# A change to a kernel

A Trainium2 kernel in raw Bass. Each change is traced through the code before it is run; then its result is given, and at the end why.

## The inputs

The reference program's inputs, by name, type and shape:

~~~text
L0_attn_a_x: float32 [4, 1024, 128]
L0_attn_a_w_in: float32 [128, 128]
L0_attn_a_w_x: float32 [128, 96]
L0_attn_a_w_dt: float32 [64, 128]
L0_attn_a_b_dt: float32 [128]
L0_attn_a_A_log: float32 [128, 16]
L0_attn_a_Dp: float32 [128]
L0_attn_b_w_in: float32 [128, 384]
L0_attn_b_b_in: float32 [384]
L0_attn_b_w_conv: float32 [384, 1, 3]
L0_attn_b_b_conv: float32 [384]
L0_attn_b_w1: float32 [3, 64]
L0_attn_b_b1: float32 [64]
L0_attn_b_w2: float32 [64, 64]
L0_attn_b_b2: float32 [64]
L0_attn_b_w3: float32 [64, 128]
L0_attn_b_filt_bias: float32 [128]
L0_attn_b_w_out: float32 [128, 128]
L0_attn_b_b_out: float32 [128]
L0_ffn_Wr: float32 [128, 8]
L0_ffn_br: float32 [8]
L0_ffn_W1: float32 [8, 128, 128]
L0_ffn_b1: float32 [8, 128]
L0_ffn_W2: float32 [8, 128, 128]
L0_ffn_b2: float32 [8, 128]
~~~

## The kernel

This version passes the check below. Parts that the changes do not touch are left out, as marked.

~~~python
from contextlib import ExitStack
import numpy as np
import concourse.bass as bass
from concourse import mybir
F32 = mybir.dt.float32
BF16 = mybir.dt.bfloat16
I32 = mybir.dt.int32
ALU = mybir.AluOpType
ACT = mybir.ActivationFunctionType
AX = mybir.AxisListType.X
P = 128
BATCH, SEQ, D = 4, 1024, 128
TOKENS = BATCH * SEQ
TILES = TOKENS // P
BT = SEQ // P
HALF = SEQ // 2
HT = HALF // P
# ... lines 18 to 20 left out
GROUPS = D // GROUP
PARTS = 3
QUARTER = 32
QG = QUARTER // GROUP
EXPERTS = 8
# ... lines 26 to 32 left out
NUMBER, FACTOR, SHIFT, GATE = D, D + 1, D + 2, D + 3
WIDE = D + 4
PREPARED = 16 * (2 * BATCH + 3)
C_ID, C_FLIP, C_TRI = 0, P, 2 * P
# ... lines 37 to 58 left out
CREDIT = 2 * GROUPS
class Plan:
# ... lines 61 to 70 left out
    def sem(self, owner, name):
        s = self.dma_sem(name)
        self.owned[owner].append(s)
        return s
    def sems(self, owner, names):
        return [self.sem(owner, n) for n in names.split()]
# ... lines 77 to 83 stand in the diff
                        eng.sem_inc(s, CREDIT)
                    for stage in self.stages[name]:
                        stage(eng)
                {"sync": block.sync, "tensor": block.tensor, "vector": block.vector, "scalar": block.scalar,
                 "gpsimd": block.gpsimd}[name](program)
def need(eng, sem, count):
    eng.wait_ge(sem, count + CREDIT)
def alone(plan, eng, name):
    eng.sem_inc(plan.passed[name], 1)
def bank(ps, i, n=1):
    return ps[:, i * HALF:(i + n) * HALF]
def by_tile(a):
    return a.rearrange("p (i d) -> p i d", d=D)
def build(nc, t):
    with ExitStack() as ctx:
        ps = ctx.enter_context(nc.psum_tensor("ps", [P, 8 * HALF], F32))
        plan = Plan(nc, ctx, ctx)
# ... lines 101 to 108 left out
             "rstd": plan.sb("rstd", [P, 3, TILES]), "shift": plan.sb("shift", [P, 3, TILES]),
# ... lines 110 to 113 left out
        with ExitStack() as early:
            plan.memory = early
            m["prepared"] = plan.dma_sem("prepared")
            m["skip"], m["skip_in"] = plan.sb("skip", [P, 1]), plan.dma_sem("skip_in")
            project(plan, ps, m, t)
            scan(plan, ps, m, t)
            plan.run()
        plan2 = Plan(nc, ctx, ctx, "2")
        mixtures_and_conv(plan2, ps, m, t)
        plan2.run()
def project(plan, ps, m, t):
    x, const = m["x"], m["const"]
    sb = plan.sb
    ident = const[:, C_ID:C_ID + P]
    m["states"] = states = sb("states", [P, GROUPS * SEQ])
    exp_z, sp_all = states[:, GROUPS * SEQ - 2 * TOKENS:GROUPS * SEQ - TOKENS], states[:, GROUPS * SEQ - TOKENS:]
    m["inp"], m["c_rows"], m["u"] = inp, c_rows, u = sb("inp", [P, TOKENS]), sb("c_rows", [P, TOKENS]), sb("u", [P, TOKENS])
    zero = sb("zero", [P, BT * WIDE])
# ... lines 132 to 136 left out
    stats, moments = sb("in_stats", [P, 2, HT, 6]), sb("in_moments", [P, 2, HT, 2])
    spread, rstd = sb("in_spread", [P, 2, HT]), sb("in_rstd", [P, 2, HT])
# ... lines 139 to 152 left out
    zero_made, half_made, rstd_done, rest_done = plan.sems("gpsimd", "zero_made half_made rstd_done rest_done")
    moments_done, xn_ready, z_taken, a_made, sp_done, dtu_done, lo_done, inp_done = plan.sems(
        "vector", "moments_done xn_ready z_taken a_made sp_done dtu_done lo_done inp_done")
    fold_psum, xt_psum, z_psum, u_psum, b_psum, c_psum, q_psum = plan.sems(
        "tensor", "fold_psum xt_psum z_psum u_psum b_psum c_psum q_psum")
    fold_done, xt_ready, abs_done, u_taken, b_taken, c_taken, a_exp, ln_done, hi_done, mid_done = plan.sems(
# ... lines 159 to 191 left out
    def _(pool):
# ... lines 193 to 196 left out
        def remainder(b):
# ... lines 198 to 200 left out
            pool.tensor_tensor(rest[:, :], sp_all[:, bass.ds(b * SEQ, SEQ)], part[:, 0:SEQ], ALU.subtract).then_inc(rest_done, 1)
        def deviation(b):
            for q in range(2):
                need(pool, moments_done, b * 2 + (q + 1))
                pool.tensor_tensor(rstd[:, q, :], spread[:, q, :], m["neg_half"][:, 0:HT], ALU.pow).then_inc(rstd_done, 1)
        deviation(0)
        deviation(1)
        with pool.Fori(1, BATCH - 1) as b:
            for q in range(2):
                need(pool, moments_done, b * 2 + (q + 3))
                pool.tensor_tensor(rstd[:, q, :], spread[:, q, :], m["neg_half"][:, 0:HT], ALU.pow).then_inc(rstd_done, 1)
# ... lines 212 to 215 left out
    def _(act):
# ... lines 217 to 223 left out
        act.copy(w_in_t[:, :], ps[:, 0:D]).then_inc(fold_done, 1)
# ... lines 225 to 227 left out
        act.copy(w_c[:, :], ps[:, 3 * HALF:3 * HALF + P]).then_inc(fold_done, 1)
        need(act, fold_psum, 3)
        act.copy(w_z[:, :], ps[:, 4 * HALF:4 * HALF + D]).then_inc(fold_done, 1)
        def logarithm(b):
            act.drain()
            cols = bass.ds(b * SEQ, SEQ)
            act.activation(exp_z[:, cols], exp_z[:, cols], ACT.Ln, bias=1.0).then_inc(ln_done, 1)
        def first_part(b):
            need(act, sp_done, b + 1)
            need(act, parts_free, b)
            act.copy(part[:, 0:SEQ], sp_all[:, bass.ds(b * SEQ, SEQ)]).then_inc(hi_done, 1)
        def second_part(b):
            need(act, rest_done, b + 1)
            act.copy(part[:, SEQ:2 * SEQ], rest[:, :]).then_inc(mid_done, 1)
        def tokens(b):
            for q in range(2):
                need(act, xt_psum, b * 2 + (q + 1))
                need(act, c_psum, b * 2 + q - 1)
                act.copy(xn_t[:, q, :], bank(ps, q)).then_inc(xt_ready, 1)
        def projections(b, q):
            cols = bass.ds(b * SEQ + q * HALF, HALF)
            need(act, z_psum, b * 2 + (q + 1))
            act.activation(exp_z[:, cols], bank(ps, 2), ACT.Abs, bias=b_dt[:, 0:1]).then_inc(abs_done, 1)
            need(act, u_psum, b * 2 + (q + 1))
            act.copy(u[:, cols], bank(ps, 3)).then_inc(u_taken, 1)
            need(act, b_psum, b * 2 + (q + 1))
            act.copy(inp[:, cols], bank(ps, 4)).then_inc(b_taken, 1)
            need(act, c_psum, b * 2 + (q + 1))
            act.copy(c_rows[:, cols], bank(ps, 5)).then_inc(c_taken, 1)
        def exponential(b):
            cols = bass.ds(b * SEQ, SEQ)
            act.drain()
# ... lines 260 to 285 left out
    def _(dve):
        def statistics_of(b, q):
            for i in range(HT):
                dve.bn_stats(stats[:, q, i, :], x[:, b * BT + q * HT + i, 0:D])
            dve.drain()
            for i in range(HT):
                dve.bn_aggr(moments[:, q, i, :], stats[:, q, i, :])
            dve.drain()
            dve.tensor_scalar(spread[:, q, :], moments[:, q, :, 1], EPS, None, ALU.add).then_inc(moments_done, 1)
        def normalize(b, q):
            need(dve, rstd_done, b * 2 + (q + 1))
            need(dve, xt_psum, b * 2 + q - 1)
            for i in range(HT):
                last = dve.tensor_scalar(xn[:, q, i * D:(i + 1) * D], x[:, b * BT + q * HT + i, 0:D],
                                         moments[:, q, i, 0:1], rstd[:, q, i:i + 1], ALU.subtract, ALU.mult)
            last.then_inc(xn_ready, 1)
        def positive(b, q):
            need(dve, abs_done, b * 2 + (q + 1))
            dve.tensor_scalar(sp_all[:, bass.ds(b * SEQ + q * HALF, HALF)], bank(ps, 2), b_dt[:, 0:1], 0.0,
                              ALU.add, ALU.max).then_inc(z_taken, 1)
        def softplus(b):
            cols = bass.ds(b * SEQ, SEQ)
            dve.drain()
            need(dve, ln_done, b + 1)
            dve.tensor_tensor(sp_all[:, cols], sp_all[:, cols], exp_z[:, cols], ALU.add).then_inc(sp_done, 1)
        def step_times_u(b):
            cols = bass.ds(b * SEQ, SEQ)
            dve.drain()
            need(dve, q_psum, b)
            need(dve, u_taken, b * 2 + 2)
            dve.scalar_tensor_tensor(out=dtu[:, :], in0=sp_all[:, cols], scalar=DT_MIN / (DT_MAX - DT_MIN), in1=u[:, cols],
                                     op0=ALU.add, op1=ALU.mult).then_inc(dtu_done, 1)
# ... lines 318 to 320 left out
        def input_rows(b):
            cols = bass.ds(b * SEQ, SEQ)
            need(dve, q_psum, b + 1)
            dve.tensor_tensor(inp[:, cols], inp[:, cols], bank(ps, 6, 2), ALU.mult).then_inc(inp_done, 1)
# ... lines 325 to 344 left out
        dve.drain()
        rep = a_neg[:, :].rearrange("p (n o) -> p n o", o=1).broadcast_to([P, STATES, GROUP])
        dve.tensor_scalar(a_range[:, :].rearrange("p (n j) -> p n j", j=GROUP), rep, DT_MAX - DT_MIN, None,
                          ALU.mult).then_inc(a_made, 1)
# ... lines 349 to 367 left out
    def _(pe):
        pe.wait_ge(ident_in, 16)
        pe.wait_ge(weights_in, 16 * 4)
        pe.transpose(ps[:, 0:D], w_in[:, :], ident).then_inc(fold_psum, 1)
# ... lines 372 to 380 left out
        def transpose(b, q):
            need(pe, xn_ready, b * 2 + (q + 1))
            need(pe, xt_ready, b * 2 + q - 1)
            for i in range(HT):
                last = pe.transpose(ps[:, q * HALF + i * P:q * HALF + (i + 1) * P], xn[:, q, i * D:(i + 1) * D], ident)
            last.then_inc(xt_psum, 1)
        def products(b, q):
            need(pe, xt_ready, b * 2 + (q + 1))
            for w, at, full, taken in ((w_z, 2, z_psum, z_taken), (w_in, 3, u_psum, u_taken),
                                       (w_b, 4, b_psum, b_taken), (w_c, 5, c_psum, c_taken)):
                need(pe, taken, b * 2 + q)
                pe.matmul(bank(ps, at), w[:, :], xn_t[:, q, :], start=True, stop=True).then_inc(full, 1)
        def step_products(b):
            need(pe, dtu_done, b + 1)
            need(pe, inp_done, b)
            for q in range(2):
                last = pe.matmul(bank(ps, 6 + q), a_range[:, :], dtu[:, q * HALF:(q + 1) * HALF], start=True, stop=True)
            last.then_inc(q_psum, 1)
# ... lines 399 to 409 left out
            step_products(b - 1)
        for q in range(2):
            products(BATCH - 1, q)
        step_products(BATCH - 2)
# ... lines 414 to 425 stand in the diff
        j -= 1
    return j
def upto(u, on_dve):
    mine = [v for v in range(GROUPS) if (v in ON_DVE) == on_dve]
    return (u // GROUPS) * len(mine) + sum(1 for v in mine if v <= u % GROUPS)
def scan(plan, ps, m, t):
    x, const, u_all = m["x"], m["const"], m["u"]
    inp, c_rows, sel, red, stack = m["inp"], m["c_rows"], m["sel"], m["red"], m["stack"]
    ident = const[:, C_ID:C_ID + P]
    h = m["states"]
    y_t = m["scratch"][:, 0:SEQ]
# ... lines 437 to 444 stand in the diff
    slot = lambda u: bank(ps, 2 * SLOTS[u], 2)
    def need_products(eng, b, u):
        need(eng, prod_dve, b * n_dve + upto(u, True))
        need(eng, prod_pool, b * n_pool + upto(u, False))
    @plan.on("tensor")
    def _(pe):
        def broadcast(b, u):
            need(pe, scanned, b * GROUPS + before(u, lambda v: SLOTS[v] == SLOTS[u]) + 1)
            g = group(u)
            for q in range(2):
                last = pe.matmul(bank(ps, 2 * SLOTS[u] + q), sel[0:PARTS * QUARTER, (g % QG) * P:(g % QG + 1) * P],
                                 stack[:, g // QG, bass.ds(b * SEQ + q * HALF, HALF)], start=True, stop=True)
            last.then_inc(dt_psum, 1)
        def state_sum(b, r, q):
            if r == 0:
                need(pe, x_added, 2 * b + (q - 1))
                pe.matmul(bank(ps, 6 + q), diag[:, :], u_all[:, bass.ds(b * SEQ + q * HALF, HALF)], start=True, stop=False)
            need_products(pe, b, QUARTERS * r + QUARTERS - 1)
            for c in range(QUARTERS):
                last = pe.matmul(ps[c * QUARTER:(c + 1) * QUARTER, (6 + q) * HALF:(7 + q) * HALF],
                                 red[:, r * QUARTER:(r + 1) * QUARTER],
                                 h[:, (QUARTERS * r + c) * SEQ + q * HALF:(QUARTERS * r + c) * SEQ + (q + 1) * HALF],
                                 start=False, stop=r == QG - 1)
# ... lines 468 to 475 stand in the diff
                if not behind and u in m["late"]["tensor"]:
                    m["late"]["tensor"][u]()
                broadcast(b, u)
                r, late = divmod(u - LAG - QUARTERS + 1, QUARTERS)
                if u - LAST_SUM - 2 in (0, 1) and behind:
                    back_to_tokens(b - 1, u - LAST_SUM - 2)
                if late in (0, 1) and (r >= 0 or behind):
                    state_sum(b if r >= 0 else b - 1, r % QG, late)
        need(pe, diag_made, 1)
# ... lines 485 to 494 left out
        for q in range(2):
            back_to_tokens(BATCH - 1, q)
    @plan.on("scalar")
    def _(act):
# ... lines 499 to 504 stand in the diff
                if not behind and u in m["late"]["scalar"]:
                    m["late"]["scalar"][u]()
                need(act, dt_psum, b * GROUPS + (u + 1))
                act.activation(slot(u), slot(u), ACT.Exp, scale=m["scale_p"][:, group(u):group(u) + 1],
# ... lines 509 to 519 stand in the diff
            alone(plan, eng, "gpsimd")
        eng.tensor_tensor(h[:, u * SEQ:(u + 1) * SEQ], h[:, u * SEQ:(u + 1) * SEQ], c_rows[:, bass.ds(b * SEQ, SEQ)],
                          ALU.mult).then_inc(done, 1)
    @plan.on("vector")
# ... lines 524 to 533 stand in the diff
                    m["late"]["vector"][u]()
                need(dve, decay_ready, b * GROUPS + (u + 1))
                need(dve, summed, 2 * (b * QG + ((u - GROUPS) // QUARTERS + 1)))
                dve.tensor_tensor_scan(h[:, u * SEQ:(u + 1) * SEQ], slot(u), inp[:, bass.ds(b * SEQ, SEQ)], 0.0,
# ... lines 538 to 553 stand in the diff
            for u in range(GROUPS):
                if u not in ON_DVE:
                    multiply(pool, prod_pool, b, u)
        for b in range(EARLY_ROWS):
            need(pool, row_moments, b + 1)
            inverse_deviations(pool, m, 0, b).then_inc(row_pow, 1)
def late_memory(plan, m, t):
    sb = plan.sb
    for name, shape, dt in (
            ("w1", [P, EXPERTS, D], F32), ("w2", [P, EXPERTS, D], F32), ("b1", [P, EXPERTS], F32), ("b2", [P, EXPERTS * D], F32),
            ("rx_t", [P, 2, SEQ], F32), ("logit", [P, BT, EXPERTS], F32), ("top", [P, BT], F32), ("below", [P, 2, BT, EXPERTS], F32),
            ("prob", [P, 2, BT, EXPERTS], F32), ("ranked", [P, BT, EXPERTS], F32), ("first", [P, 2, BT], F32),
            ("onehot", [P, 2, BT, EXPERTS], BF16), ("own", [P, EXPERTS], F32), ("prior", [P, 2, EXPERTS], BF16),
            ("total", [P, BT], F32), ("cum", [P, BT, EXPERTS], F32), ("pos", [P, BT], F32), ("offset", [P, BT], F32), ("put", [P, 2, BT], I32),
            ("home", [P, EXPERTS, HT], I32), ("empty", [P, HT], F32), ("rows", [P, 4, HT, WIDE], F32), ("scaled", [P, 2, HALF], F32),
            ("rows_t", [P, 2, HALF], F32), ("hidden", [P, 2, HALF], F32), ("kept", [P, 2, HALF], F32), ("reply", [P, EXPERTS, HALF], F32)):
        m[name] = sb(name, shape, dt)
    m["weights_in"] = plan.dma_sem("e_weights_in")
    m["stored"] = [plan.dma_sem(f"stored{layer}") for layer in range(2)]
# ... lines 573 to 576 left out
def store_rows(sp, m, layer, b):
    sp.dma_start(m["answers"][layer][b * SEQ:(b + 1) * SEQ, :].rearrange("(i p) d -> p i d", p=P),
                 m["x"][:, b * BT:(b + 1) * BT, 0:D]).then_inc(m["stored"][layer], 16)
def statistics(dve, m, use, b, first=0, tiles=BT):
    to = bass.ds(b * BT + first, tiles)
    for i in range(tiles):
        dve.bn_stats(m["stats"][:, first + i, :], m["x"][:, b * BT + first + i, 0:D])
    dve.drain()
    for i in range(tiles):
        dve.bn_aggr(m["moments"][:, first + i, :], m["stats"][:, first + i, :])
    dve.drain()
    dve.tensor_scalar(m["spread"][:, use, to], m["moments"][:, first:first + tiles, 1], EPS, None, ALU.add)
    return dve.tensor_scalar(m["neg_mean"][:, use, to], m["moments"][:, first:first + tiles, 0], -1.0, None, ALU.mult)
def inverse_deviations(pool, m, use, b):
    tiles = slice(b * BT, (b + 1) * BT)
    return pool.tensor_tensor(m["rstd"][:, use, tiles], m["spread"][:, use, tiles], m["neg_half"][:, 0:BT], ALU.pow)
def deviations(pool, m, use, b, chained, count):
    tiles = slice(b * BT, (b + 1) * BT)
    inverse_deviations(pool, m, use, b).then_inc(chained, 1)
    need(pool, chained, count)
    return pool.tensor_tensor(m["shift"][:, use, tiles], m["neg_mean"][:, use, tiles], m["rstd"][:, use, tiles], ALU.mult)
class Router:
    TRANSPOSED, LOGITS, COUNTS = 0, 6, 7
    def __init__(self, plan, ps, m, tr):
        self.plan, self.ps, self.m, self.tr = plan, ps, m, tr
        self.moments, self.centered = plan.sems("vector", "r_moments r_centered")
        self.rstd = plan.sem("gpsimd", "r_rstd")
        self.exp, self.weights = plan.sems("scalar", "r_exp r_weights")
        self.logit_psum, self.count_psum, self.weight_psum = plan.sems("tensor", "r_logit_psum r_count_psum r_weight_psum")
        self.logit_read, self.below, self.hot, self.placed = plan.sems("vector", "r_logit_read r_below r_hot r_placed")
# ... lines 607 to 611 left out
    def center(self, dve):
        m = self.m
        dve.tensor_scalar(m["center"][:, :], m["const"][:, C_ID:C_ID + P], -1.0 / D, None, ALU.add).then_inc(self.centered, 1)
        dve.tensor_scalar(m["x"][:, :, NUMBER], m["const"][:, C_TOKEN:C_TOKEN + TILES], 1.0 - TOKENS, None, ALU.add)
# ... lines 616 to 619 left out
    def take_weights(self, act):
        need(act, self.weight_psum, 1)
        act.copy(self.m["w_r"][:, :], self.ps[:, self.COUNTS * HALF:self.COUNTS * HALF + EXPERTS]).then_inc(self.weights, 1)
# ... lines 623 to 627 left out
    def transpose(self, pe, n, ready=None, count=0):
        b = n % BATCH
        self.tr.transpose(pe, "r", n, self.m["x"][:, b * BT:(b + 1) * BT, 0:D], ready, count)
    def copy(self, act, n):
        need(act, self.logit_psum, n - 1)
        self.tr.copy(act, "r", n, self.m["rx_t"][:, n % 2, :])
    def logits(self, pe, n):
# ... lines 635 to 638 left out
        for i in range(BT):
            last = pe.matmul(self.ps[:, self.LOGITS * HALF + i * EXPERTS:self.LOGITS * HALF + (i + 1) * EXPERTS],
                             self.m["rx_t"][:, n % 2, i * P:(i + 1) * P], self.m["w_r"][:, :], start=True, stop=True)
        last.then_inc(self.logit_psum, 1)
    def choose(self, dve, n):
# ... lines 644 to 650 left out
        dve.tensor_tensor(m["logit"][:, :, :], bank(self.ps, self.LOGITS)[:, 0:BT * EXPERTS].rearrange("p (i e) -> p i e", e=EXPERTS),
                          wide(m["rstd"][:, self.use(n), b * BT:(b + 1) * BT]), ALU.mult).then_inc(self.logit_read, 1)
        dve.drain()
        dve.tensor_tensor(m["logit"][:, :, :], m["logit"][:, :, :], same(m["b_r"][:, :]), ALU.add)
        dve.drain()
        dve.tensor_reduce(m["top"][:, :], m["logit"][:, :, :], AX, ALU.max)
        dve.drain()
        need(dve, self.exp, n - 1)
        dve.tensor_tensor(m["below"][:, q, :, :], m["logit"][:, :, :], wide(m["top"][:, :]), ALU.subtract).then_inc(self.below, 1)
        dve.drain()
        dve.scalar_tensor_tensor(out=m["ranked"][:, :, :], in0=m["below"][:, q, :, :], scalar=0.0, in1=rank,
                                 op0=ALU.is_equal, op1=ALU.mult)
        dve.drain()
        dve.tensor_reduce(m["first"][:, q, :], m["ranked"][:, :, :], AX, ALU.max)
        dve.drain()
        need(dve, self.count_psum, n - 1)
        dve.tensor_tensor(m["onehot"][:, q, :, :], wide(m["first"][:, q, :]), rank, ALU.is_equal).then_inc(self.hot, 1)
        if n % BATCH < BATCH - 1:
            dve.drain()
            dve.tensor_reduce(m["own"][:, :], m["onehot"][:, q, :, :].rearrange("p i e -> p e i"), AX, ALU.add)
            dve.drain()
            need(dve, self.count_psum, n)
            dve.tensor_tensor(m["prior"][:, 1 - q, :], m["prior"][:, q, :], m["own"][:, :], ALU.add)
# ... lines 674 to 677 left out
    def count(self, pe, n):
        m, q, at = self.m, n % 2, self.COUNTS * HALF
# ... lines 680 to 683 left out
        for i in range(BT - 1):
            pe.matmul(self.ps[:, at + (i + 1) * EXPERTS:at + BT * EXPERTS], m["ones"][:, :],
# ... lines 686 to 688 left out
    def place(self, dve, n):
        m, q, b = self.m, n % 2, n % BATCH
        tiles = slice(b * BT, (b + 1) * BT)
        token = m["const"][:, C_TOKEN + b * BT:C_TOKEN + (b + 1) * BT]
        column = lambda c: m["x"][:, tiles, c]
        need(dve, self.exp, n + 1)
        dve.tensor_reduce(m["total"][:, :], m["prob"][:, q, :, :], AX, ALU.add)
        dve.drain()
        dve.reciprocal(column(GATE), m["total"][:, :])
        need(dve, self.count_psum, n + 1)
        dve.tensor_tensor(m["cum"][:, :, :], bank(self.ps, self.COUNTS)[:, 0:BT * EXPERTS].rearrange("p (i e) -> p i e", e=EXPERTS),
                          m["onehot"][:, q, :, :], ALU.mult)
        dve.drain()
        dve.tensor_tensor(column(FACTOR), column(GATE), m["rstd"][:, self.use(n), tiles], ALU.mult)
        dve.tensor_reduce(m["pos"][:, :], m["cum"][:, :, :], AX, ALU.add)
        dve.drain()
        dve.tensor_tensor(column(SHIFT), column(FACTOR), m["neg_mean"][:, self.use(n), tiles], ALU.mult)
        dve.scalar_tensor_tensor(out=m["offset"][:, :], in0=m["first"][:, q, :], scalar=-float(CAP), in1=m["pos"][:, :], op0=ALU.mult, op1=ALU.add)
        dve.drain()
        dve.scalar_tensor_tensor(out=m["offset"][:, :], in0=m["offset"][:, :], scalar=float(EXPERTS * CAP), in1=token,
                                 op0=ALU.add, op1=ALU.subtract)
        dve.drain()
        dve.scalar_tensor_tensor(out=m["offset"][:, :], in0=m["pos"][:, :], scalar=float(CAP), in1=m["offset"][:, :], op0=ALU.is_lt, op1=ALU.mult)
        dve.drain()
        if n >= 2:
            dve.wait_ge(*self.scattered(n - 2))
        dve.tensor_tensor(m["put"][:, q, :], m["offset"][:, :], token, ALU.add).then_inc(self.placed, 1)
    def scatter(self, pool, n):
        m, q, b = self.m, n % 2, n % BATCH
        need(pool, self.placed, n + 1)
        for i in range(BT):
            pool.indirect_dma_start(out=m["slots"][n // BATCH], out_offset=bass.IndirectOffsetOnAxis(m["put"][:, q, i:i + 1], 0),
                                    in_=m["x"][:, b * BT + i, :], in_offset=None).then_inc(self.put_done[n], 16)
class Transposer:
    def __init__(self, plan, ps, m, order):
        self.ps, self.m, self.order = ps, m, order
        self.full, self.left = plan.sem("tensor", "tr_full"), plan.sem("scalar", "tr_left")
    def at(self, who, n):
        return 2 * (self.order.index((who, n)) + 1) if n >= 0 else 0
    def transpose(self, pe, who, n, src, ready=None, count=0, by=0):
        at = self.at(who, n)
        for i in range(BT):
            if i % HT == 0:
                need(pe, self.left, at - 3 + i // HT)
            if ready is not None and (i == 0 or by):
                need(pe, ready, count + i * by)
            last = pe.transpose(self.ps[:, i * P:(i + 1) * P], src[:, i, :], self.m["const"][:, C_ID:C_ID + P])
            if i % HT == HT - 1:
                last.then_inc(self.full, 1)
    def copy(self, act, who, n, dst):
        at = self.at(who, n)
        for h in range(2):
            need(act, self.full, at - 1 + h)
            act.copy(dst[:, h * HALF:(h + 1) * HALF], bank(self.ps, h)).then_inc(self.left, 1)
    def need_copy(self, pe, who, n, h=1):
        need(pe, self.left, self.at(who, n) - 1 + h)
class Experts:
# ... lines 746 to 755 stand in the diff
        self.all_sent = 16 * EXPERTS * HT
        self.got = [plan.dma_sem(f"got{b}") for b in range(BATCH)]
    def arrived(self, n):
        return self.rows_in[n % self.BUFFERS], 16 * (n // self.BUFFERS + 1)
    def mark(self, n, j=HT - 1):
        if n < 0:
# ... lines 762 to 776 stand in the diff
    def fetch(self, sp):
        sp.wait_ge(self.sent, self.all_sent)
        for b in range(BATCH):
            sp.dma_start(self.m["x"][:, b * BT:(b + 1) * BT, 0:D],
                         self.m["answers"][0][b * SEQ:(b + 1) * SEQ, :].rearrange("(i p) d -> p i d", p=P)).then_inc(self.got[b], 16)
    def tensor(self, pe, layer):
        m, ps, ident = self.m, self.ps, self.m["const"][:, C_ID:C_ID + P]
        begin = layer * EXPERTS
# ... lines 785 to 791 stand in the diff
        def first_tile(j):
            pe.wait_ge(self.rows_t, self.mark(begin, j) + CREDIT)
            need(pe, self.hidden, self.mark(begin, j - 2) if j > 1 else self.mark(begin - 1))
            at = (self.HIDDEN + j % 2) * HALF
            pe.matmul(ps[:, at:at + P], m["w1"][:, 0, :], m["rows_t"][:, 0, j * P:(j + 1) * P], start=True,
# ... lines 797 to 810 stand in the diff
            last.then_inc(self.rows_psum, 1)
# ... lines 812 to 824 stand in the diff
                                 m["w2"][:, e, :], start=True, stop=True)
            last.then_inc(self.reply_psum, 1)
        for j in range(HT + 2):
            if j < HT:
                turn_tile(j)
            if 1 <= j <= HT:
                first_tile(j - 1)
            if 2 <= j <= HT:
# ... lines 833 to 839 stand in the diff
            second(e)
    def scalar(self, act, layer):
        m, ps, begin = self.m, self.ps, layer * EXPERTS
        if layer == 0:
            act.wait_ge(m["weights_in"], 16 * 4)
        def copy_tile(j):
            act.wait_ge(self.rows_psum, self.mark(begin, j) + CREDIT)
            need(act, self.hidden_psum, self.mark(begin - 2))
            at = self.TILE_BANKS[j] * HALF
            act.copy(m["rows_t"][:, 0, j * P:(j + 1) * P], ps[:, at:at + P]).then_inc(self.rows_t, 1)
        def hide_tile(j):
            act.wait_ge(self.hidden_psum, self.mark(begin, j) + CREDIT)
# ... lines 852 to 857 stand in the diff
            need(act, self.hidden_psum, self.mark(n - 2))
            act.copy(m["rows_t"][:, e % 2, :], bank(ps, self.ROWS + e % 2)).then_inc(self.rows_t, 1)
        def hide(e):
            n = begin + e
            need(act, self.hidden_psum, self.mark(n))
            need(act, self.reply_psum, self.mark(n - 2))
            act.activation(m["hidden"][:, e % 2, :], bank(ps, self.HIDDEN + e % 2), ACT.Relu,
                           bias=m["b1"][:, e:e + 1]).then_inc(self.hidden, 1)
        copy_tile(0)
        for j in range(HT):
            if j + 1 < HT:
# ... lines 869 to 878 stand in the diff
            dve.wait_ge(m["weights_in"], 16 * 4)
        rows_of = lambda e: m["rows"][:, (begin + e) % self.BUFFERS, :, :]
        def scale(e):
            n, rows = begin + e, rows_of(e)
            dve.wait_ge(*self.arrived(n))
            need(dve, self.rows_psum, self.mark(n - 2))
            for j in range(HT):
                last = dve.tensor_scalar(m["scaled"][:, e % 2, j * D:(j + 1) * D], rows[:, j, 0:D], rows[:, j, FACTOR:FACTOR + 1],
                                         rows[:, j, SHIFT:SHIFT + 1], ALU.mult, ALU.add)
# ... lines 888 to 893 stand in the diff
                dve.scalar_tensor_tensor(out=m["kept"][:, e % 2, j * D:(j + 1) * D], in0=m["b2"][:, e * D:(e + 1) * D],
                                         scalar=rows[:, j, GATE:GATE + 1], in1=rows[:, j, 0:D], op0=ALU.mult, op1=ALU.add)
            dve.drain()
            dve.scalar_tensor_tensor(out=m["home"][:, e, :], in0=m["empty"][:, :], scalar=-1.0, in1=rows[:, :, NUMBER], op0=ALU.add, op1=ALU.add)
        def answer(e):
            n, rows = begin + e, rows_of(e)
            if e > 0:
                need(dve, self.reply_psum, self.mark(n))
            for j in range(HT):
# ... lines 903 to 920 stand in the diff
        m = self.m
# ... lines 922 to 928 stand in the diff
class Conv:
    U0, Y, U2, OUT = 2, 2, 4, 4
    PAD = TAPS - 1
    def __init__(self, plan, ps, m, t, tr):
        self.plan, self.ps, self.m, self.t, self.tr = plan, ps, m, t, tr
# ... lines 934 to 945 left out
        self.cleared, self.rstd, self.v_done, self.biased = plan.sems("gpsimd", "c_cleared c_rstd c_v c_biased")
        self.mlp_psum, self.flip_psum, self.u_psum, self.y_psum, self.o_psum = plan.sems(
            "tensor", "c_mlp_psum c_flip_psum c_u_psum c_y_psum c_o_psum")
        self.mlp_exp, self.row_abs, self.toep_done, self.normal, self.u_done, self.s_first = plan.sems(
            "scalar", "c_mlp_exp c_row_abs c_toep c_normal c_u c_s_first")
        self.mlp, self.moments, self.s_done, self.y_read, self.z_done, self.x_done = plan.sems(
# ... lines 952 to 964 left out
    def filter_sync(self, sp):
# ... lines 966 to 969 left out
        shifted = bass.AP(tensor=taps.tensor, offset=taps.offset, ap=[[1, P], [1, 2 * P]])
# ... lines 971 to 974 left out
    def filter_tensor(self, pe):
        at = lambda i: slice((2 + i) * HALF, (2 + i) * HALF + 1)
        pe.wait_ge(self.weights_in, self.n_weights)
        need(pe, self.cleared, 1)
        pe.matmul(self.ps[0:FW, at(0)], self.w1[:, :], self.time0[:, :], start=True, stop=True).then_inc(self.mlp_psum, 1)
        need(pe, self.mlp, 2)
        pe.matmul(self.ps[0:FW, at(1)], self.w2[:, :], self.col[:, 0, 3:4], start=True, stop=True).then_inc(self.mlp_psum, 1)
# ... lines 982 to 987 left out
    def filter_scalar(self, act):
        act.wait_ge(self.weights_in, self.n_weights)
        act.activation(self.row[:, 1, :], self.row[:, 0, :], ACT.Abs).then_inc(self.row_abs, 1)
        for layer in range(2):
            need(act, self.mlp, 2 * layer + 1)
            act.activation(self.col[:, layer, 1:2], self.col[:, layer, 0:1], ACT.Exp, scale=-1.0).then_inc(self.mlp_exp, 1)
        need(act, self.row_abs, 1)
        act.activation(self.row[:, 1, :], self.row[:, 1, :], ACT.Exp, scale=-0.0).then_inc(self.mlp_exp, 1)
    def toeplitz_scalar(self, act):
        need(act, self.flip_psum, 1)
        act.copy(self.toep[:, :], self.ps[:, 5 * HALF:5 * HALF + 2 * P]).then_inc(self.toep_done, 1)
    def filter_vector(self, dve):
        dve.wait_ge(self.weights_in, self.n_weights)
        for layer, bias in ((0, self.b1), (1, self.b2)):
            c = lambda i: self.col[:, layer, i:i + 1]
            need(dve, self.mlp_psum, layer + 1)
            dve.tensor_tensor(c(0), self.ps[0:FW, (2 + layer) * HALF:(2 + layer) * HALF + 1], bias[:, :], ALU.add).then_inc(self.mlp, 1)
            need(dve, self.mlp_exp, layer + 1)
            dve.tensor_scalar(c(1), c(1), 1.0, None, ALU.add)
            dve.drain()
            dve.reciprocal(c(2), c(1))
            dve.drain()
            dve.tensor_tensor(c(3), c(0), c(2), ALU.mult).then_inc(self.mlp, 1)
        need(dve, self.mlp_exp, 3)
        need(dve, self.mlp_psum, 3)
        dve.tensor_tensor(self.row[:, 2, :], self.ps[0:1, 4 * HALF:4 * HALF + D], self.row[:, 1, :], ALU.mult).then_inc(self.mlp, 1)
    def normalize(self, act, b):
        need(act, self.rstd, b + 1)
        need(act, self.tr.full, self.tr.at("c", b - 2))
        for i in range(BT):
            tile = b * BT + i
            act.activation(self.xn[:, b % 2, i * D:(i + 1) * D], self.m["x"][:, tile, 0:D], ACT.Identity,
                           scale=self.m["rstd"][:, 1, tile:tile + 1], bias=self.m["shift"][:, 1, tile:tile + 1]).then_inc(self.normal, 1)
    def transpose(self, pe, b):
        self.tr.transpose(pe, "c", b, by_tile(self.xn[:, b % 2, :]), self.normal, b * BT + 1, 1)
    def copy(self, act, b):
        need(act, self.u_psum, 2 * b - 2)
        self.tr.copy(act, "c", b, self.xt[:, b % 2, :])
    def streams(self, pe, b):
        for s, at in enumerate((self.U0, self.U2)):
# ... lines 1028 to 1031 left out
            for q in range(2):
                self.tr.need_copy(pe, "c", b, q)
                last = pe.matmul(bank(self.ps, at + q), self.w_in[:, s, :], self.xt[:, b % 2, q * HALF:(q + 1) * HALF],
                                 start=True, stop=True)
            last.then_inc(self.u_psum, 1)
    def take_streams(self, act, b):
        q = b % 2
        for s, at in enumerate((self.U0, self.U2)):
            need(act, self.u_psum, 2 * b + s + 1)
            need(act, self.s_done, 2 * b - 2 + s)
            act.activation(self.u[:, q, s, self.PAD:], bank(self.ps, at, 2), ACT.Identity,
                           bias=self.b_in[:, 2 * s:2 * s + 1]).then_inc(self.u_done, 1)
    def first_tap(self, act, b):
        q = b % 2
        for s in range(2):
            need(act, self.u_done, 2 * b + s + 1)
            need(act, self.z_done, b - 1)
            act.activation(self.s[:, q, s, :], self.u[:, q, s, 0:SEQ], ACT.Identity, scale=self.w_tap[:, s, 0:1],
                           bias=self.b_tap[:, 2 * s:2 * s + 1]).then_inc(self.s_first, 1)
    def taps(self, dve, b):
        q = b % 2
        for j in range(1, TAPS):
            for s in range(2):
                if j == 1:
                    need(dve, self.s_first, 2 * b + s + 1)
                last = dve.scalar_tensor_tensor(out=self.s[:, q, s, :], in0=self.u[:, q, s, j:j + SEQ],
                                                scalar=self.w_tap[:, s, j:j + 1], in1=self.s[:, q, s, :],
                                                op0=ALU.mult, op1=ALU.add)
                if j == TAPS - 1:
                    last.then_inc(self.s_done, 1)
            if j < TAPS - 1:
                dve.drain()
    def product(self, pool, b):
# ... lines 1065 to 1067 left out
        pool.tensor_tensor(self.v[:, q, :], self.s[:, q, 1, :], self.s[:, q, 0, :], ALU.mult).then_inc(self.v_done, 1)
    def bias(self, pool, b):
# ... lines 1070 to 1073 left out
        pool.tensor_tensor(x, x, self.b_out[:, :].rearrange("p (o d) -> p o d", o=1).broadcast_to([P, BT, D]),
                           ALU.add).then_inc(self.biased, 1)
# ... lines 1076 to 1080 left out
    def long_conv(self, pe, b):
# ... lines 1082 to 1084 left out
        for h in range(2):
            self.tr.need_copy(pe, "v", b, h)
            first = h * HT
            steps = [(first, 2), (first + 2, 2), (first + 1, 2), (first + HT - 1, 1)] + ([(first - 1, 0)] if h else [])
            for j, tiles in steps:
                y0, t0, n = (j, 0, tiles) if tiles else (j + 1, 1, 1)
                last = pe.matmul(self.ps[:, self.Y * HALF + y0 * P:self.Y * HALF + (y0 + n) * P],
                                 self.vt[:, b % 2, j * D:(j + 1) * D], self.toep[:, t0 * P:(t0 + n) * P],
                                 start=j == first, stop=(j, tiles) == steps[-1])
        last.then_inc(self.y_psum, 1)
    def gate_y(self, dve, b):
# ... lines 1096 to 1099 left out
        dve.scalar_tensor_tensor(out=self.z[:, q, :], in0=self.v[:, q, :], scalar=self.filt_bias[:, 0:1],
                                 in1=bank(self.ps, self.Y, 2), op0=ALU.mult, op1=ALU.add).then_inc(self.y_read, 1)
        dve.drain()
        dve.tensor_tensor(self.z[:, q, :], self.z[:, q, :], self.s[:, q, 0, :], ALU.mult).then_inc(self.z_done, 1)
    def output(self, pe, b):
# ... lines 1105 to 1107 left out
        for i in range(BT):
            last = pe.matmul(self.ps[:, self.OUT * HALF + i * D:self.OUT * HALF + (i + 1) * D], self.z[:, b % 2, i * P:(i + 1) * P],
                             self.w_out[:, :], start=True, stop=True)
        last.then_inc(self.o_psum, 1)
    def add(self, dve, b):
# ... lines 1113 to 1115 left out
        dve.tensor_tensor(x, x, by_tile(bank(self.ps, self.OUT, 2)), ALU.add).then_inc(self.x_done, 1)
        dve.drain()
# ... lines 1118 to 1122 left out
def mixtures_and_conv(plan, ps, m, t):
# ... lines 1124 to 1132 left out
    second = lambda b: BATCH + b
# ... lines 1134 to 1149 left out
    def _(pe):
# ... lines 1151 to 1156 left out
        row_steps((lambda b: conv.output(pe, b), 2),
                  (lambda b: conv.transpose(pe, b), 0), (lambda b: conv.streams(pe, b), 0),
                  (lambda b: conv.v_transpose(pe, b), 1), (lambda b: router.count(pe, second(b)), 3),
                  (lambda b: conv.long_conv(pe, b), 1),
                  (lambda b: router.transpose(pe, second(b), conv.x_done, b + 1), 2), (lambda b: router.logits(pe, second(b)), 2))
        experts.tensor(pe, 1)
    @plan.on("scalar")
    def _(act):
        router.take_weights(act)
        row_steps((lambda b: router.probabilities(act, b), 1), (lambda b: router.copy(act, b), 0))
# ... lines 1167 to 1170 left out
        row_steps((lambda b: conv.copy(act, b), 0), (lambda b: conv.normalize(act, b + 1) if b + 1 < BATCH else None, 0),
                  (lambda b: conv.take_streams(act, b), 0),
                  (lambda b: conv.v_copy(act, b), 1), (lambda b: router.probabilities(act, second(b)), 3),
                  (lambda b: conv.first_tap(act, b), 0),
                  (lambda b: router.copy(act, second(b)), 2))
        experts.scalar(act, 1)
    @plan.on("vector")
    def _(dve):
# ... lines 1179 to 1192 left out
        def convolved(b):
            conv.add(dve, b)
            router.statistics(dve, second(b))
        for b in range(BATCH):
            fetched(b)
        row_steps((lambda b: conv.taps(dve, b), 1), (convolved, 2),
                  (lambda b: router.choose(dve, second(b)), 3),
                  (lambda b: router.place(dve, second(b)), 3), (lambda b: conv.gate_y(dve, b), 1))
        experts.vector(dve, 1)
    @plan.on("gpsimd")
    def _(pool):
# ... lines 1204 to 1209 left out
            need(pool, conv.moments, b + 1)
            deviations(pool, m, 1, b, c_pow, b + 1).then_inc(conv.rstd, 1)
        experts.gpsimd(pool, 0)
        for b in range(BATCH):
# ... lines 1214 to 1220 stand in the diff
    from concourse.bass_utils import run_bass_kernel_spmd as run
    nc = bacc.Bacc("TRN2", target_bir_lowering=False, num_devices=1)
    a = {n.removeprefix("L0_").replace("attn_a_", "a_").replace("attn_b_", "b_").replace("ffn_", "f_"): np.asarray(v)
         for n, v in inputs.items()}
# ... lines 1225 to 1237 left out
    return run(nc, [arrays], core_ids=[0]).results[0]["out"]
~~~

## The check

Each version is built for the chip and then run in the instruction-level simulator with its race detector on. The run must end, and the outputs must be finite and agree with the reference within bounds. A version can fail by a data race, a semaphore race, a deadlock, NaN or inf, wrong values, a read of memory that it has not written, or a refusal by the build. The simulator fills memory that was never written with NaN and refuses most reads of bytes that still belong to an earlier tile.

## Change 1, to the kernel above

~~~diff
--- before.py
+++ after.py
@@ -77,7 +77,7 @@
     def on(self, engine):
         return self.stages[engine].append
     def run(self):
-        with self.nc.Block() as block:
+        with self.nc.Block(no_gpsimd_drain=True) as block:
             for name in self.ENGINES:
                 def program(eng, name=name):
                     for s in self.owned[name]:
@@ -414,12 +414,11 @@
         need(pe, c_taken, 2 * BATCH)
         need(pe, z_taken, 2 * BATCH)
         late["tensor"] = {3: lambda: step_products(BATCH - 1)}
-ON_DVE = (1, 4, 7, 10, 13)
+ON_DVE = (9,)
 SLOTS = [u % 3 for u in range(GROUPS - 1)] + [1]
 QUARTERS = D // QUARTER
 LAG = 8
 LAST_SUM = (GROUPS - 1 + LAG) % GROUPS
-AHEAD = 1
 def before(u, same):
     j = u - 1
     while not same(j % GROUPS):
@@ -437,8 +436,8 @@
     diag = plan.sb("diag", [P, P])
     warm = plan.sb("warm", [P, 1])
     dt_psum, summed, y_psum = plan.sems("tensor", "dt_psum summed y_psum")
-    decay_ready, y_taken = plan.sems("scalar", "decay_ready y_taken")
-    scanned, prod_dve, x_added, row_moments, diag_made = plan.sems("vector", "scanned prod_dve x_added row_moments diag_made")
+    decay_ready, y_taken, x_added = plan.sems("scalar", "decay_ready y_taken x_added")
+    scanned, prod_dve, row_moments, diag_made = plan.sems("vector", "scanned prod_dve row_moments diag_made")
     prod_pool, row_pow = plan.sems("gpsimd", "prod_pool row_pow")
     n_dve, n_pool = len(ON_DVE), GROUPS - len(ON_DVE)
     group = lambda u: QG * (u % QUARTERS) + u // QUARTERS
@@ -468,8 +467,10 @@
             last.then_inc(summed, 1)
         def back_to_tokens(b, q):
             need(pe, y_taken, 2 * b + (q + 1))
+            pe.matmul(bank(ps, 6 + q), ident, x[:, bass.ds(b * BT + q * HT, HT), 0:D], start=True, stop=False)
             for i in range(q * HT, (q + 1) * HT):
-                last = pe.transpose(ps[:, 6 * HALF + i * P:6 * HALF + (i + 1) * P], y_t[:, i * P:(i + 1) * P], ident)
+                last = pe.matmul(ps[:, 6 * HALF + i * P:6 * HALF + (i + 1) * P], y_t[:, i * P:(i + 1) * P], ident, start=False,
+                                 stop=i == (q + 1) * HT - 1)
             last.then_inc(y_psum, 1)
         def row(b, behind):
             for u in range(GROUPS):
@@ -499,6 +500,9 @@
         def take_sums(b, q):
             need(act, summed, 2 * QG * b + (2 * QG - 1 + q))
             act.copy(y_t[:, q * HALF:(q + 1) * HALF], bank(ps, 6 + q)).then_inc(y_taken, 1)
+        def take_rows(b, q):
+            need(act, y_psum, 2 * b + (q + 1))
+            act.copy(x[:, bass.ds(b * BT + q * HT, HT), 0:D], by_tile(bank(ps, 6 + q))).then_inc(x_added, 1)
         act.activation(warm[:, :], m["bias_p"][:, 0:1], ACT.Exp)
         def row(b, behind):
             for u in range(GROUPS):
@@ -509,11 +513,15 @@
                                bias=m["bias_p"][:, group(u):group(u) + 1]).then_inc(decay_ready, 1)
                 if behind and u - LAST_SUM in (0, 1):
                     take_sums(b - 1, u - LAST_SUM)
+                if behind and u - LAST_SUM - 3 in (0, 1):
+                    take_rows(b - 1, u - LAST_SUM - 3)
         row(0, False)
         with act.Fori(1, BATCH) as b:
             row(b, True)
         for q in range(2):
             take_sums(BATCH - 1, q)
+        for q in range(2):
+            take_rows(BATCH - 1, q)
     def multiply(eng, done, b, u):
         need(eng, scanned, b * GROUPS + (u + 1))
         if eng is plan.nc.gpsimd:
@@ -524,10 +532,6 @@
     def _(dve):
         dve.wait_ge(m["skip_in"], 16)
         dve.tensor_scalar(diag[:, :], ident, m["skip"][:, 0:1], None, ALU.mult).then_inc(diag_made, 1)
-        def add_to_x(b, q):
-            need(dve, y_psum, 2 * b + (q + 1))
-            rows = x[:, bass.ds(b * BT + q * HT, HT), 0:D]
-            dve.tensor_tensor(rows, rows, by_tile(bank(ps, 6 + q)), ALU.add).then_inc(x_added, 1)
         def row(b, behind):
             for u in range(GROUPS):
                 if not behind and u in m["late"]["vector"]:
@@ -538,16 +542,12 @@
                                        ALU.mult, ALU.add).then_inc(scanned, 1)
                 if u - 1 in ON_DVE:
                     multiply(dve, prod_dve, b, u - 1)
-                step = u + AHEAD - LAST_SUM
-                if behind and step in (2, 3):
-                    add_to_x(b - 1, step - 2)
         row(0, False)
         with dve.Fori(1, BATCH) as b:
             row(b, True)
         for b in range(EARLY_ROWS):
+            need(dve, x_added, 2 * b + 2)
             statistics(dve, m, 0, b).then_inc(row_moments, 1)
-        for q in range(2):
-            add_to_x(BATCH - 1, q)
     @plan.on("gpsimd")
     def _(pool):
         with pool.Fori(0, BATCH) as b:
@@ -746,10 +746,11 @@
     ROWS, HIDDEN, REPLY = 0, 2, 4
     TILE_BANKS = (0, 1, 6, 7)
     BUFFERS = 4
+    EARLY = 3
     def __init__(self, plan, ps, m, router):
         self.plan, self.ps, self.m, self.router = plan, ps, m, router
         self.rows_psum, self.hidden_psum, self.reply_psum = plan.sems("tensor", "e_rows_psum e_hidden_psum e_reply_psum")
-        self.rows_t, self.hidden = plan.sems("scalar", "e_rows_t e_hidden")
+        self.rows_t, self.hidden, self.act_scaled = plan.sems("scalar", "e_rows_t e_hidden e_act_scaled")
         self.scaled, self.reply = plan.sems("vector", "e_scaled e_reply")
         self.rows_in = [plan.dma_sem(f"e_rows_in{i}") for i in range(self.BUFFERS)]
         self.sent = plan.dma_sem("e_sent")
@@ -762,15 +763,26 @@
             return 0
         layer, e = divmod(n, EXPERTS)
         return layer * (HT + EXPERTS - 1) + (j + 1 if e == 0 else HT + e)
+    def by_vector(self, n, j=HT - 1):
+        layer, e = divmod(n, EXPERTS)
+        return layer * (HT + self.EARLY - 1) + (j + 1 if e == 0 else HT + e)
+    def by_scalar(self, n):
+        if n < 0:
+            return 0
+        layer, e = divmod(n, EXPERTS)
+        return layer * (EXPERTS - self.EARLY) + max(0, e - self.EARLY + 1)
+    def tiles(self, n, j=HT - 1):
+        return n * HT + j + 1 if n >= 0 else 0
     def former(self, n):
-        return self.mark(n - 1 if n % EXPERTS == 1 else n - 2)
+        return n - 1 if n % EXPERTS == 1 else n - 2
     def sync(self, sp, layer):
         m = self.m
         for b in range(BATCH):
             sp.wait_ge(*self.router.scattered(layer * BATCH + b))
         for e in range(EXPERTS):
             n = layer * EXPERTS + e
-            need(sp, self.reply, self.mark(n - self.BUFFERS))
+            need(sp, self.reply, self.tiles(n - self.BUFFERS))
+            need(sp, self.act_scaled, self.by_scalar(n - self.BUFFERS))
             sp.dma_start(m["rows"][:, n % self.BUFFERS, :, :].rearrange("p j d -> p (j d)"),
                          m["slots"][layer][e * CAP:(e + 1) * CAP, :].rearrange("(p j) d -> p (j d)", p=P)
                          ).then_inc(self.rows_in[n % self.BUFFERS], 16)
@@ -785,7 +797,7 @@
         if layer == 0:
             pe.wait_ge(m["weights_in"], 16 * 4)
         def turn_tile(j):
-            pe.wait_ge(self.scaled, self.mark(begin, j) + CREDIT)
+            pe.wait_ge(self.scaled, self.by_vector(begin, j) + CREDIT)
             need(pe, self.rows_t, self.mark(begin - 1))
             at = self.TILE_BANKS[j] * HALF
             pe.transpose(ps[:, at:at + P], m["scaled"][:, 0, j * D:(j + 1) * D], ident).then_inc(self.rows_psum, 1)
@@ -797,14 +809,17 @@
                       stop=True).then_inc(self.hidden_psum, 1)
         def second_tile(j):
             pe.wait_ge(self.hidden, self.mark(begin, j) + CREDIT)
-            need(pe, self.reply, self.mark(begin, j - 2) if j > 1 else self.mark(begin - 1))
+            need(pe, self.reply, self.tiles(begin, j - 2) if j > 1 else self.tiles(begin - 1))
             at = (self.REPLY + j % 2) * HALF
             pe.matmul(ps[:, at:at + D], m["hidden"][:, 0, j * P:(j + 1) * P], m["w2"][:, 0, :], start=True,
                       stop=True).then_inc(self.reply_psum, 1)
         def transpose(e):
             n = begin + e
-            need(pe, self.scaled, self.mark(n))
-            need(pe, self.rows_t, self.former(n))
+            if e < self.EARLY:
+                pe.wait_ge(self.scaled, self.by_vector(n) + CREDIT)
+            else:
+                pe.wait_ge(self.act_scaled, self.by_scalar(n) + CREDIT)
+            need(pe, self.rows_t, self.mark(self.former(n)))
             at = (self.ROWS + e % 2) * HALF
             for j in range(HT):
                 last = pe.transpose(ps[:, at + j * P:at + (j + 1) * P], m["scaled"][:, e % 2, j * D:(j + 1) * D], ident)
@@ -812,13 +827,13 @@
         def first(e):
             n = begin + e
             need(pe, self.rows_t, self.mark(n))
-            need(pe, self.hidden, self.former(n))
+            need(pe, self.hidden, self.mark(self.former(n)))
             pe.matmul(bank(ps, self.HIDDEN + e % 2), m["w1"][:, e, :], m["rows_t"][:, e % 2, :], start=True,
                       stop=True).then_inc(self.hidden_psum, 1)
         def second(e):
             n = begin + e
             need(pe, self.hidden, self.mark(n))
-            need(pe, self.reply, self.former(n))
+            need(pe, self.reply, self.tiles(self.former(n)))
             at = (self.REPLY + e % 2) * HALF
             for j in range(HT):
                 last = pe.matmul(ps[:, at + j * D:at + (j + 1) * D], m["hidden"][:, e % 2, j * P:(j + 1) * P],
@@ -833,7 +848,10 @@
                 second_tile(j - 2)
         transpose(1)
         second_tile(HT - 1)
-        for e in range(1, EXPERTS):
+        first(1)
+        second(1)
+        transpose(2)
+        for e in range(2, EXPERTS):
             first(e)
             if e + 1 < EXPERTS:
                 transpose(e + 1)
@@ -852,6 +870,15 @@
             need(act, self.reply_psum, self.mark(begin - 2))
             at = (self.HIDDEN + j % 2) * HALF
             act.activation(m["hidden"][:, 0, j * P:(j + 1) * P], ps[:, at:at + P], ACT.Relu, bias=m["b1"][:, 0:1]).then_inc(self.hidden, 1)
+        def scale(e):
+            n = begin + e
+            rows = m["rows"][:, n % self.BUFFERS, :, :]
+            act.wait_ge(*self.arrived(n))
+            need(act, self.rows_psum, self.mark(n - 2))
+            for j in range(HT):
+                last = act.activation(m["scaled"][:, e % 2, j * D:(j + 1) * D], rows[:, j, 0:D], ACT.Identity,
+                                      scale=rows[:, j, FACTOR:FACTOR + 1], bias=rows[:, j, SHIFT:SHIFT + 1])
+            last.then_inc(self.act_scaled, 1)
         def turn(e):
             n = begin + e
             need(act, self.rows_psum, self.mark(n))
@@ -869,10 +896,15 @@
                 copy_tile(j + 1)
             hide_tile(j)
         turn(1)
-        for e in range(1, EXPERTS):
+        hide(1)
+        turn(2)
+        scale(3)
+        for e in range(2, EXPERTS):
             hide(e)
             if e + 1 < EXPERTS:
                 turn(e + 1)
+            if e + 2 < EXPERTS:
+                scale(e + 2)
     def vector(self, dve, layer):
         m, ps, begin = self.m, self.ps, layer * EXPERTS
         if layer == 0:
@@ -888,6 +920,7 @@
                 if e == 0 or j == HT - 1:
                     last.then_inc(self.scaled, 1)
         def keep(e):
+            dve.wait_ge(*self.arrived(begin + e))
             rows = rows_of(e)
             dve.tensor_scalar(m["empty"][:, :], rows[:, :, NUMBER], 0.0, 2.0 * TOKENS, ALU.is_equal, ALU.mult)
             for j in range(HT):
@@ -903,18 +936,16 @@
                 at = (self.REPLY + j % 2) * HALF if e == 0 else (self.REPLY + e % 2) * HALF + j * D
                 if e == 0:
                     need(dve, self.reply_psum, self.mark(n, j))
-                last = dve.scalar_tensor_tensor(out=m["reply"][:, e, j * D:(j + 1) * D], in0=ps[:, at:at + D],
-                                                scalar=rows[:, j, GATE:GATE + 1], in1=m["kept"][:, e % 2, j * D:(j + 1) * D],
-                                                op0=ALU.mult, op1=ALU.add)
-                if e == 0 or j == HT - 1:
-                    last.then_inc(self.reply, 1)
+                dve.scalar_tensor_tensor(out=m["reply"][:, e, j * D:(j + 1) * D], in0=ps[:, at:at + D],
+                                         scalar=rows[:, j, GATE:GATE + 1], in1=m["kept"][:, e % 2, j * D:(j + 1) * D],
+                                         op0=ALU.mult, op1=ALU.add).then_inc(self.reply, 1)
             dve.drain()
         scale(0)
         for e in range(EXPERTS):
             if e == 0:
                 scale(1)
             keep(e)
-            if 1 <= e < EXPERTS - 1:
+            if 1 <= e < self.EARLY - 1:
                 scale(e + 1)
             answer(e)
     def gpsimd(self, pool, layer):
@@ -922,7 +953,7 @@
         pool.wait_ge(m["stored"][layer], 16 * BATCH)
         for e in range(EXPERTS):
             for j in range(HT):
-                need(pool, self.reply, self.mark(layer * EXPERTS + e, j))
+                pool.wait_ge(self.reply, self.tiles(layer * EXPERTS + e, j) + CREDIT)
                 pool.indirect_dma_start(out=m["answers"][layer], out_offset=bass.IndirectOffsetOnAxis(m["home"][:, e, j:j + 1], 0),
                                         in_=m["reply"][:, e, j * D:(j + 1) * D], in_offset=None, bounds_check=TOKENS - 1,
                                         oob_is_err=False).then_inc(self.sent, 16)
@@ -1214,7 +1245,6 @@
             conv_rstd(b)
         row_steps((lambda b: conv.product(pool, b), 1), (lambda b: router.deviations(pool, second(b)), 2), (lambda b: router.scatter(pool, second(b)), 3),
                   (lambda b: conv.bias(pool, b), 0))
-        pool.drain()
         experts.gpsimd(pool, 1)
 def kernel(**inputs):
     import concourse.bacc as bacc
~~~

### Trace

1. Hunks in order.
 - `Block(no_gpsimd_drain=True)` for both plans.
 - `ON_DVE` becomes `(9,)` and `AHEAD` goes.
 - `x_added` moves from "vector" to "scalar".
 - `back_to_tokens` gains an identity matmul of `x` into bank 6+q, and its transposes become accumulating matmuls.
 - `take_rows` is added on ScalarE and `add_to_x` is removed from VectorE. `statistics` gains a wait on `x_added`.
 - Experts: new `EARLY`, `act_scaled`, `by_vector`, `by_scalar`, `tiles`. `former` now returns an index, and `reply` counts 4 per expert.
 - Tensor, scalar and vector expert loops are reordered. `keep` gains an `arrived` wait.
 - `pool.drain()` is removed.

2. Constants: HT = 4, HALF = 512, QUARTERS = 4. GROUP is left out. With GROUP = 8, GROUPS = 16, QG = 4 and LAST_SUM = 23 % 16 = 7.

3. Does the accumulation in `back_to_tokens` give x + y^T? The first matmul is ident^T @ x over [P, 4, 128], 512 columns, all of bank 6+q with `start=True`. The next four add y_t[tile]^T @ ident into the 128-column pieces. For q=1, i = 4..7 gives columns 6*512+512 onward, which is bank 7. The Trainium skill's PSUM page says that a first matmul clears the bits of the bank and sets those of its columns, so the four later ones add. x is fp32 in SBUF with unit inner step, legal as a moving operand. `stop` falls only on the last piece; the same page says that `last_mm` has no observable effect. The arithmetic closes.

4. Is bank 6+q free for that start? `need(pe, y_taken, 2*b+(q+1))` comes first, and `take_sums` increments it after reading bank 6+q. Afterwards `take_rows` waits on `y_psum` and reads the bank. The next `state_sum` at r == 0 waits on `x_added` 2b+q-1, which is exactly `take_rows(b-1, q)`. For b=0 that is a count of -1 or 0 plus CREDIT, met by the owner's initial increment, now on scalar. No bank conflict.

5. Can the row loops lock?
 - PE runs state_sum r=3 of b-1 at u=7,8, back_to_tokens at u=9,10, and r=0 of b at u=11,12.
 - ScalarE runs take_sums at u=7,8 and take_rows at u=10,11.
 - take_rows at ScalarE u=10 needs PE's u=9 work. At u=11 it needs PE's u=10 work.
 - PE u=11 waits for x_added from ScalarE u=10, whose `dt_psum` came from broadcast(10), earlier on PE. PE u=12 likewise waits for ScalarE u=11, behind broadcast(11).
 - At the tail, take_sums for both halves, then take_rows, match PE's final back_to_tokens.
 No cycle.

6. Who else touches x and y_t? The PE read of x follows the load through VectorE's normalization and `xn_ready`. ScalarE overwrites x after `y_psum`, hence after the PE read, and VectorE's earlier reads precede PE's transposes. `y_t` is rewritten by `take_sums(b)` only after ScalarE waited for `y_psum` of b-1 in `take_rows`. VectorE `statistics(b)` waits for `x_added >= 2b+2`, both halves of row b. The rows reached later are read in the second block, behind the first block's end.

7. Do product counts follow `ON_DVE = (9,)`? VectorE gives 1 per row, at u=10 through `u - 1 in ON_DVE`; Pool gives 15. `upto(11, True)` = 1, `upto(11, False)` = 11; `upto(7, True)` = 0. State-sum r=2 runs at u=19, that is u=3 of the next row, after product 9 was issued at u=10. Pool waits only on `scanned`. A scan at u=12 of row b needs r=3 of b-1, produced by PE at u=7,8, behind no broadcast later than 8. Closed.

8. Expert counts.
 - `scaled`: 4 for e=0, 1 for e=1, 1 for e=2, total 6 = HT+EARLY-1. VectorE calls scale(0), scale(1), and scale(2) at e=1, since `1 <= e < 2`.
 - `act_scaled`: scale(3), then scale(4..7) at e=2..5, total 5; by_scalar(3) = 1 and by_scalar(7) = 5.
 - Layer 1: by_vector(8,0) = 7, by_scalar(11) = 6.
 - `reply`: 4 per expert, tiles(7) = 32, tiles(8,0) = 33.
 All counts agree with their increments.

9. Is `scaled[:, e%2]` safe with two writers? ScalarE scale(3) waits for `rows_psum` mark(1), so PE has read what VectorE's scale(1) wrote. VectorE's layer 1 scale(0) waits for mark(6), PE's read of what ScalarE wrote. PE waits by_vector for e<3 and by_scalar otherwise. Ordered.

10. Are `rows` buffers reloaded too early? Sync for n=7 waits `tiles(3)` = 16 and by_scalar(3) = 1. n=12 waits tiles(8) = 36 and by_scalar(8) = 5; expert 8 is scaled on VectorE, before its answer. `keep` now waits `arrived(n)` itself, needed where ScalarE scales. The increment of `rows_in` by the next load follows both waiters, so no foreign increment can meet the wait.

11. PE, ScalarE and VectorE order by hand.
 - PE: transpose(1), second_tile(3), first(1), second(1), transpose(2), first(2), transpose(3), second(2).
 - ScalarE: turn(1), hide(1), turn(2), scale(3), hide(2), turn(3), scale(4).
 - VectorE: keep(0), answer(0), keep(1), scale(2), answer(1), keep(2).
 - transpose(2) needs scale(2), which stands before answer(1) and needs only the load and mark(0). transpose(3) needs scale(3), which needs only the load and mark(1). scale(7) on ScalarE, after turn(6), needs load 7, hence answer(3) and second(3), which PE issues before first(4).
 No cycle. Layer 1 repeats with offsets 11, 6, 5 and 32.

12. Banks: second(1) writes bank 5 after tiles(0) = 4, which covers expert 0's tiles in banks 4 and 5. second(2) writes bank 4 after the same four. transpose(1) writes bank 1 after mark(0), which covers tile banks 0, 1, 6 and 7. hide(1) in layer 1 waits `reply_psum` mark(7). Clean.

13. Finer `reply` and `home`: Pool now reads home[e] after the first answer tile of e. `keep(e)` writes home before those answers on VectorE, whose queue the skill calls strict FIFO. Expert 0 already had this per-tile form; the new case is the same pair of instructions. Pool's tile j reads exactly the tile that increment j+1 closes.

14. Missing drains. Removing `pool.drain()` leaves `experts.gpsimd(pool, 1)`, which waits on `stored` and then on `reply` per tile; no read depends on the drain directly. The block flag matters more: the last printed Pool work of block 1 is `inverse_deviations(...).then_inc(row_pow, 1)`, writing `rstd`, read by VectorE in block 2. No printed line waits on `row_pow`. The lines in `choose` before the read and the second block's Pool opening are left out. The Trainium skill's PSUM page warns that a sequencer increment is no completion signal. This stays open; Pool's h products are closed through `need_products`.

15. Weighing: every count, bank and order that is printed closes. The riskiest printed access is ScalarE's `scaled` write beside VectorE's and PE's use, closed by `need(act, self.rows_psum, self.mark(n - 2))`. What remains is a possible race on `rstd` across the undrained block end, resting on unseen lines. The forecast is a pass, with a data race as the main alternative.

Verdict before the run: it passes the check (chance of passing: 70 in 100).

### Result

The version failed with a data race.

~~~text
RaceCondition: Single-core race (core 0)
READ(rstd) without proper synchronization with prior op WRITE(rstd) which is Pool instruction #81, but this READ is only synchronized with Pool instructions through #80.
Prior Instruction I-1581 :  PL TensorTensor wait:S[row_moments]>=33 out=[dt.float32@rstd_set:[[96, 128], [1, 8]]] in=[dt.float32@spread_set:[[96, 128], [1, 8]], dt.float32@neg_half_set:[[32, 128], [1, 8]]] op=AluOpType.pow  update:S[row_pow]++1
Current Instruction I-2579 : DVE TensorTensor wait:S[r_logit_psum]>=33 out=[dt.float32@logit_set:[[64, 128], [1, 64]]] in=[dt.float32@ps_set+3072:[[4096, 128], [1, 64]], dt.float32@rstd_set:[[96, 128], [1, 8], [0, 8]]] op=AluOpType.mult  update:S[r_logit_read]++1
~~~

## Trying a fix

Step 14 found this fault: Pool #81, I-1581, writes `rstd` and raises `row_pow`, while DVE's I-2579 in the second block knows Pool only through #80. VectorE needs a wait on `row_pow`; the end of its `scan` stage covers all `EARLY_ROWS` before any later reader.

~~~diff
--- before.py
+++ after.py
@@ -549,4 +549,5 @@
             need(dve, x_added, 2 * b + 2)
             statistics(dve, m, 0, b).then_inc(row_moments, 1)
+        need(dve, row_pow, EARLY_ROWS)
     @plan.on("gpsimd")
     def _(pool):
~~~

Pool raises `row_pow` once per early row, so the wait for `EARLY_ROWS` plus `CREDIT` covers every such power. All `row_moments` increments precede it on VectorE, so no cycle arises, and VectorE carries the order into the second block. No count or space changes. The main risk is a second fault hidden behind this one, likely in the expert phase or from the removed Pool drain, where some lines are left out. Chance of passing: 82 in 100.

The patched version passed the check.

The run confirms that this wait was the missing order; it compared no other place for it, and the patched version was not run on a chip. The patch cures the fault and keeps `no_gpsimd_drain=True` for both blocks. VectorE gives up finishing the first block before Pool's last early-row power. The wait could perhaps also stand in `choose` before the `rstd` read, with `row_pow` handed over in `m`; that was not run, and it rests on left-out lines of `Plan` that keep the semaphore and its count into the second block.

## Why change 1 failed

The deciding rule comes from the Trainium skill's PSUM page: an increment attached to the producing instruction fires on its completion, while a sequencer step waits only for dispatch; a drain waits for idle. A reader on another engine needs a wait on an increment that covers the write's completion, or a barrier behind a drain of the writing engine. Before the change, the default Pool drain at the block's end protected the `rstd` read. A chip has no guarantee against a stale `rstd` without it. Much work lies between the two, so a bad read may be rare (not run).

The trace in hindsight. Step 14 found the pair and named the flag, then left it with "This stays open", and step 15 forecast a pass because part of `choose` is left out. The printed code weighed the other way. `row_pow` is a local of `scan`, made by `plan.sems("gpsimd", "prod_pool row_pow")`; before the patch no printed line stored it or waited on it, and the second block runs under a new `Plan`. The flag itself says that the Pool drain is gone, and the last Pool write of that block has a reader after it. That made the race the likelier outcome. Step 15 is therefore wrong where it says that every printed order closes, and where it names the `scaled` write as the riskiest printed access: the `rstd` pair had no printed wait at all.

The recounted semaphore numbers in steps 2, 7 and 8 hold; the message's 33 agrees with the CREDIT of 32 that step 2's supposed GROUPS of 16 gives.

To carry over. When a change removes the GpSimd drain at the end of a block, list that engine's last reads and writes there and, for each later conflicting access on any engine, GpSimd included, find a wait that covers their completion, directly or through a chain of waits or a later drain. If no printed line gives one, count the pair as likely unordered.
